# A change to a kernel

A Trainium2 kernel in Tile for eight cores. Each change is traced through the code before it is run; then its result is given, and at the end why.

## The inputs

From the reference program:

~~~python
kernel_name = 'mk_vit_tower_postln_d1_tok_img256_r4_887709'
~~~

The reference program's inputs, by name, type and shape, before any split over the cores:

~~~text
x: bfloat16 [4, 64, 128, 64]
L0_tok_W: bfloat16 [64, 1152]
L0_attn_Wq: bfloat16 [64, 64]
L0_attn_bq: bfloat16 [64]
L0_attn_Wk: bfloat16 [64, 64]
L0_attn_bk: bfloat16 [64]
L0_attn_Wv: bfloat16 [64, 64]
L0_attn_bv: bfloat16 [64]
L0_ffn_Wq_pk: bfloat16 [64, 512]
L0_ffn_pk_keys: bfloat16 [2, 64, 8, 32]
L0_ffn_Wq: bfloat16 [64, 512]
L0_ffn_keys_table: bfloat16 [32768, 64]
L0_ffn_values_table: bfloat16 [32768, 64]
L0_ffn_Wo: bfloat16 [512, 64]
~~~

## The kernel

This version passes the check below.

~~~python
import numpy as np
import ml_dtypes
import concourse.bass as bass
from concourse import mybir
DT = mybir.dt
A = mybir.AluOpType
AF = mybir.ActivationFunctionType
AX = mybir.AxisListType
F32, F16, BF = DT.float32, DT.float16, DT.bfloat16
NEG = -1e30
EPS_SEL = 2.0 ** -10
CUT = 40.0
ALL = ("core_a", "core_b", "hbm")
RG = [list(range(8))]
def input_shard_spec():
    return {
        "x": (("core_a", "core_b"), None, None, None),
        "L0_ffn_pk_keys": (None, None, ALL, None),
        "L0_ffn_Wq": (None, ALL),
        "L0_ffn_keys_table": (ALL, None),
        "L0_ffn_values_table": (ALL, None),
        "L0_ffn_Wo": (ALL, None),
    }
def _consts():
    k = np.arange(9)[:, None]
    p = np.arange(16)[None]
    ang = 2 * np.pi * k * p / 16
    dft = np.concatenate([np.cos(ang), -np.sin(ang)]) / 4.0
    dft[np.abs(dft) < 1e-12] = 0.0
    i = np.arange(128)
    ident = np.eye(128, dtype=np.float32)
    m_qk = np.where(i[None, :] <= i[:, None], 0.0, NEG)
    m_kq = np.where(i[:, None] <= i[None, :], 0.0, NEG)
    sq = np.concatenate([ident, m_qk, m_kq], axis=1).astype(ml_dtypes.bfloat16)
    off = np.stack([np.full(128, NEG), np.zeros(128)]).astype(np.float32)
    return dft.astype(np.float16), sq, off
def kernel(tc, ins, outs):
    nc = tc.nc
    V, S, G, PE = nc.vector, nc.scalar, nc.gpsimd, nc.tensor
    dft_np, sq_np, off_np = _consts()
    dft_d = nc.inline_tensor(dft_np, name="c_dft")
    sq_d = nc.inline_tensor(sq_np, name="c_sq")
    off_d = nc.inline_tensor(off_np, name="c_off")
    pid = nc.partition_id()
    half = pid % 2
    from contextlib import ExitStack
    with ExitStack() as st:
        cp = st.enter_context(tc.tile_pool(name="const", bufs=1))
        wp = st.enter_context(tc.tile_pool(name="work", bufs=2))
        psx = st.enter_context(tc.tile_pool(name="psx", bufs=3, space=bass.MemoryType.PSUM))
        psm = st.enter_context(tc.tile_pool(name="psm", bufs=3, space=bass.MemoryType.PSUM))
        psk = st.enter_context(tc.tile_pool(name="psk", bufs=2, space=bass.MemoryType.PSUM))
        pso = psm
        def ptile(name):
            return psm.tile([128, 512], F32, name=name, tag="m")
        xf = cp.tile([128, 72, 64], BF, name="xf")
        wtok = cp.tile([18, 64, 2, 64], BF, name="wtok")
        dft = cp.tile([18, 16], F16, name="dft")
        x = ins["x"]
        nc.sync.dma_start(out=wtok[:, :, 0, :], in_=ins["L0_tok_W"].rearrange("d (q c) -> q d c", c=64))
        nc.scalar.dma_start(out=dft[:], in_=dft_d[:, :])
        nc.sync.dma_start(out=xf[0:64, :, :], in_=x[0, :, 0:72, :])
        nc.sync.dma_start(out=xf[64:128, 0:64, :], in_=x[0, :, 64:128, :])
        sq = cp.tile([128, 384], BF, name="sq")
        nc.scalar.dma_start(out=sq[:], in_=sq_d[:, :])
        ident, m_qk, m_kq = sq[:, 0:128], sq[:, 128:256], sq[:, 256:384]
        wqa = cp.tile([128, 64], BF, name="wqa")
        wka = cp.tile([128, 64], BF, name="wka")
        wva = cp.tile([128, 65], BF, name="wva")
        for t in (wqa, wka, wva):
            V.memset(t[:], 0.0)
        V.memset(wva[64:65, 64:65], 1.0)
        for t, w, b in ((wqa, "Wq", "bq"), (wka, "Wk", "bk"), (wva, "Wv", "bv")):
            nc.scalar.dma_start(out=t[0:64, 0:64], in_=ins["L0_attn_" + w][:, :])
        for t, w, b in ((wqa, "Wq", "bq"), (wka, "Wk", "bk"), (wva, "Wv", "bv")):
            nc.sync.dma_start(out=t[64:65, 0:64], in_=ins["L0_attn_" + b][:].unsqueeze(0))
        kin = cp.tile([128, 64], BF, name="kin")
        V.memset(kin[:], 0.0)
        for p in range(2):
            nc.sync.dma_start(out=kin[64 * p:64 * p + 64, 32 * p:32 * p + 32],
                              in_=ins["L0_ffn_pk_keys"][p, :, 0, :])
        offv = cp.tile([128, 1], F32, name="offv")
        nc.sync.dma_start(out=offv[:], in_=off_d[bass.ds(half, 1), :].rearrange("a p -> p a"))
        wx = cp.tile([64, 128], BF, name="wx")
        for p in range(2):
            nc.sync.dma_start(out=wx[:, p * 32:p * 32 + 32],
                              in_=ins["L0_ffn_Wq_pk"][:, bass.ds(pid * 32 + p * 256, 32)])
        nc.sync.dma_start(out=wx[:, 64:128], in_=ins["L0_ffn_Wq"][:, :])
        wo = cp.tile([128, 64], BF, name="wo")
        V.memset(wo[64:128, :], 0.0)
        nc.sync.dma_start(out=wo[0:64, :], in_=ins["L0_ffn_Wo"][:, :])
        tab = cp.tile([128, 32, 128], BF, name="tab")
        nc.sync.dma_start(out=tab[:, :, 0:64], in_=ins["L0_ffn_values_table"].rearrange("(c p) d -> p c d", p=128))
        nc.sync.dma_start(out=tab[:, :, 64:128], in_=ins["L0_ffn_keys_table"].rearrange("(c p) d -> p c d", p=128))
        wz = cp.tile([128, 512], BF, name="wz")
        V.memset(wz[:], 0.0)
        ones = cp.tile([128, 128], BF, name="ones")
        V.memset(ones[:], 1.0)
        act0 = cp.tile([128, 1], F32, name="act0")
        S.activation(act0[:], wz[:, 0:1], AF.Exp)
        ps_w = ptile("ps_w")
        for i in range(16):
            PE.matmul(ps_w[:], wz[:, 0:128], wz[:], start=True, stop=True)
        h0s = cp.tile([128, 1024], F16, name="h0s")
        V.memset(h0s[64:128, :], 1.0)
        q1 = cp.tile([128, 512], F16, name="q1")
        V.memset(q1[64:128, :], 0.0)
        k1 = cp.tile([128, 1024], F16, name="k1")
        V.memset(k1[64:128, :], 1.0)
        neghalf = cp.tile([128, 4], F32, name="neghalf")
        G.memset(neghalf[:], -0.5)
        kaug = cp.tile([128, 64, 64], BF, name="kaug")
        kaf = kaug[:].rearrange("q a b -> q (a b)")
        G.memset(kaf[64:128, :], 1.0)
        qg = [cp.tile([128, 512], F16, name=f"qg{i}") for i in range(3)]
        for t in qg:
            G.memset(t[64:128, :], 0.0)
        vt = [cp.tile([128, 512], BF, name=f"vt{i}") for i in range(2)]
        for t in vt:
            G.memset(t[64:128, :], 0.0)
        qa = cp.tile([128, 4096], F16, name="qa")
        kx = cp.tile([128, 4096], F16, name="kx")
        vwa = cp.tile([128, 32, 65], F16, name="vwa")
        kbd = cp.tile([128, 128], BF, name="kbd")
        G.memset(kbd[:], 0.0)
        G.memset(vwa[:, :, 64:65], 1.0)
        G.memset(qa[0:64, :], 0.0)
        G.memset(kx[0:64, :], 1.0)
        ps_ma = psx.tile([128, 32, 16], F32, name="ps_ma", tag="x")
        ps_mb = psx.tile([128, 32, 16], F32, name="ps_mb", tag="x")
        for g in range(4):
            gs = slice(g * 16, g * 16 + 16)
            V.tensor_copy(wtok[:, gs, 1, :], wtok[:, gs, 0, :])
            for d in range(g * 16, g * 16 + 16):
                PE.matmul((ps_ma if d < 32 else ps_mb)[:, d % 32, :], wtok[:, d, :, :].rearrange("q u c -> q (u c)"), dft[:],
                          start=True, stop=True)
        m16 = cp.tile([128, 16, 64], F16, name="m16")
        S.copy(m16[:, :, 0:32], ps_ma[:].rearrange("q d p -> q p d"))
        V.tensor_copy(m16[:, :, 32:64], ps_mb[:].rearrange("q d p -> q p d"))
        V.tensor_copy(xf[64:128, 64:72, :], xf[64:128, 63:64, :].broadcast_to([64, 8, 64]))
        xv = xf[:].rearrange("q (n p) v -> q n p v", p=8)
        ps_l, ps_u = ptile("ps_l"), ptile("ps_u")
        for p in range(16):
            n0, pp = (0, p) if p < 8 else (1, p - 8)
            for u, ps in ((0, ps_l), (1, ps_u)):
                PE.matmul(ps[0:64, :], m16[64 * u:64 * u + 64, p, :],
                          xv[64 * u:64 * u + 64, n0:n0 + 8, pp, :].rearrange("q n v -> q v n"),
                          start=(p == 0), stop=(p == 15))
        h0v = h0s[0:64, :].rearrange("q (h v n) -> q h v n", h=2, n=16)
        for hf in range(2):
            vs = bass.ds(half * 32, 32) if hf == 0 else bass.ds(32 - half * 32, 32)
            for u, ps in ((0, ps_l), (1, ps_u)):
                src = ps[0:64, :].rearrange("q (v n) -> q v n", n=8)[:, vs, :]
                dst = h0v[:, hf, :, 8 * u:8 * u + 8]
                V.tensor_copy(dst, src)
        ps = ptile("ps_kt")
        PE.matmul(ps[0:64, 0:128], kin[:], ident, start=True, stop=True)
        S.copy(kbd[0:64, :], ps[0:64, 0:128])
        G.tensor_copy(kaug[0:32, :, :], kbd[0:32, 0:64].unsqueeze(1).broadcast_to([32, 64, 64]))
        G.tensor_copy(kaug[32:64, :, :], kbd[32:64, 64:128].unsqueeze(2).broadcast_to([32, 64, 64]))
        ps = ptile("ps_q")
        PE.matmul(ps[0:64, :], wqa[:], h0s[:, 0:512], start=True, stop=True)
        S.mul(q1[0:64, :], ps[0:64, :], 0.125)
        for i in range(2):
            ps = psx.tile([128, 512], F32, name="ps_k", tag="x")
            PE.matmul(ps[0:64, :], wka[:], h0s[:, i * 512:i * 512 + 512], start=True, stop=True)
            (S.copy if i else V.tensor_copy)(k1[0:64, i * 512:i * 512 + 512], ps[0:64, :])
        v1 = cp.tile([128, 8, 65], F16, name="v1")
        h0t = cp.tile([128, 4, 64], F32, name="h0t")
        def layernorm(z, out_of, n):
            st6 = wp.tile([128, 4, 6], F32, name="st6", tag="st6")
            mv = wp.tile([128, 4, 2], F32, name="mv", tag="mv")
            rstd = wp.tile([128, 4], F32, name="rstd", tag="rstd")
            for i in range(n):
                V.bn_stats(st6[:, i, :], z[:, i, :])
            for i in range(n):
                V.bn_aggr(mv[:, i, :], st6[:, i, :])
            V.tensor_scalar(rstd[:, 0:n], mv[:, 0:n, 1], 1e-5, None, A.add)
            G.tensor_tensor(out=rstd[:, 0:n], in0=rstd[:, 0:n], in1=neghalf[:, 0:n], op=A.pow)
            yield
            for i in range(n):
                V.tensor_scalar(out_of(i), z[:, i, :], mv[:, i, 0:1], rstd[:, i:i + 1], A.subtract, A.mult)
        hall = [cp.tile([64, 8, 256], F16, name=f"hall{i}") for i in range(2)]
        def attn1(hq):
            c0, tiles = 256 * hq, (2 * hq, 2 * hq + 1)
            mx = cp.tile([128, 2, 2], F32, name=f"mx1{hq}")
            for k, i in enumerate(tiles):
                w = (i + 1) * 128
                ps = psx.tile([128, 512], F32, name="ps_s", tag="x")
                PE.matmul(ps[:, w - 128:w], ident, m_qk, start=True, stop=True)
                PE.matmul(ps[:, 0:w], q1[:, i * 128:i * 128 + 128], k1[:, 0:w], start=False, stop=True, skip_group_check=True)
                V.tensor_reduce(mx[:, k, 0:1], ps[:, 0:w], axis=AX.X, op=A.max)
                ps = psx.tile([128, 512], F32, name="ps_s", tag="x")
                PE.matmul(ps[:], q1[:, i * 128:i * 128 + 128], k1[:, 512:1024], start=True, stop=True)
                V.tensor_reduce(mx[:, k, 1:2], ps[:], axis=AX.X, op=A.max)
            yield
            mxo = cp.tile([128, 2], F32, name=f"mxo1{hq}")
            V.scalar_tensor_tensor(out=mxo[:], in0=mx[:, :, 1], scalar=offv[:, 0:1], in1=mx[:, :, 0], op0=A.add, op1=A.max)
            nmx = cp.tile([128, 2], BF, name=f"nmx1{hq}")
            V.tensor_scalar(nmx[:], mxo[:], -1.0, None, A.mult)
            ps = ptile("ps_row")
            for k in range(2):
                PE.matmul(ps[64:65, k * 128:k * 128 + 128], nmx[:, k:k + 1], ident, start=True, stop=True)
            S.copy(q1[64:65, c0:c0 + 256], ps[64:65, 0:256])
            yield
            groups = [(4, 5), (6, 7), (0, 1), (2, 3)][:3 + hq]
            probs = []
            for grp in groups:
                ps = ptile("ps_st")
                pt = wp.tile([128, 512], F16, name="pt", tag="pt", bufs=6)
                off = 0
                for kb in grp:
                    lo = max(kb * 128 - c0, 0) if kb < 4 else 0
                    diag = kb in tiles
                    n = 256 - lo
                    if diag:
                        PE.matmul(ps[:, off:off + 128], ident, m_kq, start=True, stop=True)
                    PE.matmul(ps[:, off:off + n], k1[:, kb * 128:kb * 128 + 128], q1[:, c0 + lo:c0 + 256],
                              start=not diag, stop=True, skip_group_check=True)
                    probs.append((kb, lo, off, pt))
                    off += n
                S.activation(pt[:, 0:off], ps[:, 0:off], AF.Exp, bias=(offv[:, 0:1] if grp[0] >= 4 else 0.0))
            yield
            po = pso.tile([128, 2, 65], F32, name="po1", tag="m")
            first = True
            for kb, lo, o, pt in probs:
                for k in range(lo // 128, 2):
                    PE.matmul(po[:, k, :], pt[:, o + k * 128 - lo:o + k * 128 - lo + 128], v1[:, kb, :],
                              start=first, stop=True, skip_group_check=True)
                    first = False
            yield
            rs = cp.tile([128, 2], F32, name=f"rs1{hq}")
            V.reciprocal(rs[:], po[:, :, 64])
            z1 = cp.tile([128, 2, 64], F32, name=f"z1{hq}")
            for k in range(2):
                V.scalar_tensor_tensor(out=z1[:, k, :], in0=po[:, k, 0:64], scalar=rs[:, k:k + 1], in1=h0t[:, tiles[k], :],
                                       op0=A.mult, op1=A.add)
            h16 = cp.tile([128, 2, 64], F16, name=f"h16{hq}")
            for _ in layernorm(z1[:], lambda k: h16[:, k, :], 2):
                pass
            yield
            ht = cp.tile([64, 256], F16, name=f"ht{hq}")
            ps = ptile("ps_ht")
            for k in range(2):
                PE.matmul(ps[0:64, k * 128:k * 128 + 128], h16[:, k, :], ident, start=True, stop=True)
            V.tensor_copy(ht[:], ps[0:64, 0:256])
            with tc.collective(replica_groups=RG, shared_outs=[hall[hq][:]], sems=1) as cc:
                (recv,) = cc.sems
                cc.remote_dma_broadcast_einops(hall[hq][:], ht[:], remote_sem=recv, repeat="R p f -> S p R f")
                cc.wait_inc(recv, 16, acquire=[hall[hq][:]])
            yield
        def values1():
            for g in range(2):
                ps = ptile("ps_v")
                pv = ps[:, 0:260].rearrange("q (a b) -> q a b", b=65)
                for i in range(4):
                    t = g * 4 + i
                    PE.matmul(pv[:, i, :], h0s[:, t * 128:t * 128 + 128], wva[:], start=True, stop=True)
                S.copy(v1[:, g * 4:g * 4 + 4, :], pv)
            ps = ptile("ps_h0t")
            ph = ps[:, 0:256].rearrange("q (a b) -> q a b", b=64)
            for i in range(4):
                PE.matmul(ph[:, i, :], h0s[0:64, i * 128:i * 128 + 128], ident[0:64, 0:64], start=True, stop=True)
            S.copy(h0t[:], ph)
        ET = mybir.EngineType
        a0, a1 = attn1(0), attn1(1)
        pe_order = ExitStack()
        pe_order.enter_context(tc.manual_schedule(engines={ET.PE}))
        next(a0)
        values1()
        next(a0)
        next(a0)
        next(a0)
        next(a0)
        next(a1)
        next(a0)
        next(a1)
        next(a1)
        wx_s = cp.tile([64, 128], BF, name="wx_s")
        V.tensor_copy(wx_s[:, 0:64], wx[:, 0:64])
        V.tensor_scalar(wx_s[:, 64:128], wx[:, 64:128], 0.125, None, A.mult)
        part = cp.tile([128, 4, 512], F16, name="part")
        hres = cp.tile([64, 4, 128], F16, name="hres")
        zbs, rzs = {}, {}
        crow = nc.dram_tensor("crow", [8, 8, 128], F16)
        mrow = nc.dram_tensor("mrow", [16, 4, 128], F16)
        zrow = nc.dram_tensor("zrow", [8, 4, 128], F32)
        def front(r, i0=0, n=4):
            qr = qg[r % 3]
            if i0 == 0:
                rzs[r] = wp.tile([128, 4], F32, name="rz", tag="rz", bufs=4)
            ca, cb = i0 * 128, (i0 + n) * 128
            ps = ptile("ps_qp")
            for c in range(ca, cb, 256):
                PE.matmul(ps[:, c:c + 256], wx_s[:], hall[c // 256][:, r, :], start=True, stop=True)
            yield
            S.copy(qr[0:64, ca:cb], ps[0:64, ca:cb])
            S.copy(qa[64:128, r * 512 + ca:r * 512 + cb], ps[64:128, ca:cb])
            yield
            ps = ptile("ps_s2")
            for i in range(n):
                c0 = (i0 + i) * 128
                PE.matmul(ps[:, i * 128:i * 128 + 128], qr[:, c0:c0 + 128], kbd[:], start=True, stop=True)
            yield
            sv = ps[:].rearrange("q (a b) -> q a b", b=128)
            if r > 0:
                ss = wp.tile([128, 4, 128], F32, name="ss", tag="ss")
                S.copy(ss[:], sv)
                sv = ss[:]
                yield
            t16 = wp.tile([128, 4, 2, 16], F32, name="t16", tag="t16")
            for i in range(n):
                src = [sv[:, i, p * 64:p * 64 + 64] for p in range(2)]
                s2 = [wp.tile([128, 64], F32, name="s2", tag="s2", bufs=8) for _ in range(2)]
                for p in range(2):
                    V.max(t16[:, i, p, 0:8], src[p])
                for p in range(2):
                    V.match_replace(s2[p][:], in_to_replace=t16[:, i, p, 0:8], in_values=src[p], imm_value=-3e38)
                for p in range(2):
                    V.max(t16[:, i, p, 8:16], s2[p][:])
                yield
            cand = wp.tile([128, 4, 60], F32, name="cand", tag="cand")
            off = 0
            for a0, a1, nb in ((0, 1, 16), (1, 4, 8), (4, 8, 3), (8, 16, 1)):
                na = a1 - a0
                V.tensor_tensor(out=cand[:, 0:n, off:off + na * nb].rearrange("q i (a b) -> q i a b", b=nb),
                                in0=t16[:, 0:n, 1, 0:nb].unsqueeze(2).broadcast_to([128, n, na, nb]),
                                in1=t16[:, 0:n, 0, a0:a1].unsqueeze(3).broadcast_to([128, n, na, nb]), op=A.add)
                off += na * nb
            yield
            f16_ = wp.tile([128, 4, 16], F32, name="f16_", tag="f16_")
            for i in range(0, n, 2):
                c2 = [wp.tile([128, 60], F32, name="c2", tag="c2", bufs=4) for _ in range(2)]
                for k in range(2):
                    V.max(f16_[:, i + k, 0:8], cand[:, i + k, :])
                for k in range(2):
                    V.match_replace(c2[k][:], in_to_replace=f16_[:, i + k, 0:8], in_values=cand[:, i + k, :], imm_value=-3e38)
                for k in range(2):
                    V.max(f16_[:, i + k, 8:16], c2[k][:])
                yield
            cc_ = wp.tile([128, 4], F32, name="cc_", tag="cc_")
            chl = wp.tile([128, 2, 4], F16, name="chl", tag="chl")
            V.scalar_tensor_tensor(out=cc_[:, 0:n], in0=f16_[:, 0:n, 0], scalar=EPS_SEL - CUT, in1=f16_[:, 0:n, 15],
                                   op0=A.add, op1=A.max)
            V.tensor_scalar(cc_[:, 0:n], cc_[:, 0:n], -1.0, EPS_SEL, A.mult, A.add)
            V.tensor_copy(chl[:, 0, 0:n], cc_[:, 0:n])
            V.tensor_tensor(out=f16_[:, 0:n], in0=f16_[:, 0:n], in1=cc_[:, 0:n].unsqueeze(2).broadcast_to([128, n, 16]), op=A.add)
            V.tensor_tensor(out=chl[:, 1, 0:n], in0=cc_[:, 0:n], in1=chl[:, 0, 0:n], op=A.subtract)
            if r > 1:
                nc.sync.dma_start(out=crow[r].rearrange("a p -> p a"), in_=chl[:].rearrange("p h i -> p (h i)"))
                nc.sync.dma_start(out=qr[64:66, :], in_=crow[r].rearrange("(h i) p -> h (i p)", h=2))
            else:
                ps = ptile("ps_c")
                for i in range(n):
                    PE.matmul(ps[64:66, i * 128:i * 128 + 128], chl[:, :, i], ident, start=True, stop=True)
                yield
                S.copy(qr[64:66, i0 * 128:(i0 + n) * 128], ps[64:66, 0:n * 128])
            yield
            ez = wp.tile([128, 4, 16], BF, name="ez", tag="ez")
            S.activation(ez[:, 0:n], f16_[:, 0:n], AF.Exp)
            yield
            rz = rzs[r]
            V.tensor_reduce(rz[:, i0:i0 + n], ez[:, 0:n], axis=AX.X, op=A.add)
            V.reciprocal(rz[:, i0:i0 + n], rz[:, i0:i0 + n])
            nc.sync.dma_start(out=zrow[r, i0:i0 + n, :].rearrange("a p -> p a"), in_=rz[:, i0:i0 + n])
            if i0 + n == 4:
                zb = wp.tile([128, 512], F32, name="zb", tag="zb", bufs=3)
                nc.sync.dma_start(out=zb[:], in_=zrow[r].rearrange("a p -> (a p)").unsqueeze(0).broadcast_to([128, 512]))
                zbs[r] = zb
            yield
        def values(r):
            ps = ptile("ps_vw")
            pw = ps[:, 0:256].rearrange("q (a b) -> q a b", b=64)
            for i in range(4):
                PE.matmul(pw[:, i, :], vt[r % 2][:, i * 128:i * 128 + 128], wo[:], start=True, stop=True)
            yield
            V.tensor_tensor(out=vwa[:, r * 4:r * 4 + 4, 0:64], in0=pw,
                            in1=rzs.pop(r)[:].unsqueeze(2).broadcast_to([128, 4, 64]), op=A.mult)
            yield
        oas = {}
        def attn(r, kr):
            diag = kr == r
            k0, q0 = kr * 512, r * 512
            mx = wp.tile([128, 4], F32, name="mx", tag="mx")
            pend = []
            for i in range(4):
                q = qa[:, q0 + i * 128:q0 + i * 128 + 128]
                w = (i + 1) * 128 if diag else 512
                ps = ptile("ps_s")
                if diag:
                    PE.matmul(ps[:, w - 128:w], ident, m_qk, start=True, stop=True)
                PE.matmul(ps[:, 0:w], q, kx[:, k0:k0 + w], start=not diag, stop=True, skip_group_check=True)
                if pend:
                    V.tensor_reduce(*pend.pop(), axis=AX.X, op=A.max)
                pend.append((mx[:, i:i + 1], ps[:, 0:w]))
                yield
            V.tensor_reduce(*pend.pop(), axis=AX.X, op=A.max)
            nmx = wp.tile([128, 4], F16, name="nmx", tag="nmx")
            merge = diag and r % 2 == 1
            if merge:
                V.tensor_scalar(nmx[:], mx[:], -1.0, 0.0, A.mult, A.min)
            else:
                V.tensor_scalar(nmx[:], mx[:], -1.0, None, A.mult)
            yield
            p0 = 32 if diag else 0
            if r == 7 and diag:
                ps = ptile("ps_row")
                for i in range(4):
                    PE.matmul(ps[p0:p0 + 1, i * 128:i * 128 + 128], nmx[:, i:i + 1], ident, start=True, stop=True)
                yield
                S.copy(qa[p0:p0 + 1, q0:q0 + 512], ps[p0:p0 + 1, :])
            else:
                m = mrow[r + 8 * diag]
                nc.sync.dma_start(out=m.rearrange("a p -> p a"), in_=nmx[:])
                nc.sync.dma_start(out=qa[p0:p0 + 1, q0:q0 + 512], in_=m.rearrange("a p -> (a p)").unsqueeze(0))
                yield
            yield "gate"
            if merge:
                fa = wp.tile([128, 4], F32, name="fa", tag="fa")
                S.activation(fa[:], nmx[:], AF.Exp)
            po = pso.tile([128, 4, 65], F32, name="po", tag="m")
            def pv():
                kb, lo, pt = pend.pop(0)
                for i in range(lo // 128, 4):
                    PE.matmul(po[:, i, :], pt[:, i * 128:i * 128 + 128], vwa[:, kr * 4 + kb, :],
                              start=(kb == 0 and i == 0), stop=True, skip_group_check=True)
            for kb in range(4):
                lo = kb * 128 if diag else 0
                ps = ptile("ps_st")
                if diag:
                    PE.matmul(ps[:, lo:lo + 128], ident, m_kq, start=True, stop=True)
                PE.matmul(ps[:, lo:512], kx[:, k0 + kb * 128:k0 + kb * 128 + 128], qa[:, q0 + lo:q0 + 512],
                          start=not diag, stop=True, skip_group_check=True)
                if pend:
                    pv()
                pt = wp.tile([128, 512], F16, name="pt", tag="pt", bufs=6)
                S.activation(pt[:, lo:512], ps[:, lo:512], AF.Exp)
                pend.append((kb, lo, pt))
                yield "st"
            pv()
            if merge:
                oa = oas.pop(r)
                V.tensor_tensor(out=oa[:], in0=oa[:], in1=fa[:].unsqueeze(2).broadcast_to([128, 4, 65]), op=A.mult)
            yield "st"
            if not diag:
                oa = cp.tile([128, 4, 65], F32, name=f"oa{r}")
                V.tensor_copy(oa[:], po[:])
                oas[r] = oa
                yield
                return
            src = po
            if merge:
                src = wp.tile([128, 4, 65], F32, name="om", tag="om")
                V.tensor_tensor(out=src[:], in0=po[:], in1=oa[:], op=A.add)
            rs = wp.tile([128, 4], F32, name="rs", tag="rs")
            V.reciprocal(rs[:], src[:, :, 64])
            V.tensor_tensor(out=part[:, r // 2, (r % 2) * 256:(r % 2) * 256 + 256].rearrange("q (a b) -> q a b", b=64),
                            in0=src[:, :, 0:64], in1=rs[:].unsqueeze(2).broadcast_to([128, 4, 64]), op=A.mult)
            if r % 2:
                exchs.append(exchange(r // 2))
            yield
        def exchange(g):
            prc = wp.tile([128, 8, 64], F16, name="prc", tag="prc")
            with tc.collective(replica_groups=RG, shared_outs=[prc[:]], sems=1) as cc:
                (recv,) = cc.sems
                cc.remote_dma_broadcast_einops(prc[:], part[:, g, :].rearrange("p (s f) -> p s f", f=64),
                                               remote_sem=recv, rearrange="R p S f -> S p R f")
                cc.wait_inc(recv, 16, acquire=[prc[:]])
            for _ in range(5):
                yield
            ps = ptile("ps_y")
            PE.matmul(ps[:, 0:64], hres[:, g, :], ident[0:64, 0:64], start=True, stop=False)
            for h in range(8):
                PE.matmul(ps[:, 0:64], ident, prc[:, h, :], start=False, stop=(h == 7))
            yield
            y = wp.tile([128, 64], BF, name="y", tag="y")
            for _ in layernorm(ps[:, 0:64].unsqueeze(1), lambda i: y[:], 1):
                yield
                yield
                yield
            yall = wp.tile([128, 8, 64], BF, name="yall", tag="yall")
            with tc.collective(replica_groups=RG, shared_outs=[yall[:]], sems=1) as cc:
                (recv,) = cc.sems
                cc.remote_dma_broadcast_einops(yall[:], y[:], remote_sem=recv, repeat="R p f -> S p R f")
                cc.wait_inc(recv, 16, acquire=[yall[:]])
            nc.sync.dma_start(out=outs[0][g, :, :].rearrange("(t p) d -> p t d", p=128), in_=yall[:])
            yield
        units = [(0, h * 256, 256, list(range(4 * k, 4 * k + 4))) for h in range(2) for k in range(8)]
        units += [(r, 0, 512, [2 * k, 2 * k + 1]) for r in range(1, 8) for k in range(16)]
        NU = len(units)
        f0 = front(0, 0, 2)
        f1 = front(0, 2, 2)
        for _ in range(4):
            next(f0)
        next(a1)
        for _ in range(4):
            next(f0)
        next(a1)
        next(a1)
        for _ in f0:
            pass
        for _ in range(3):
            next(f1)
        pe_order.close()
        fronts, attns, exchs, ret = [], [], [], []
        kvs, left = {}, {r: 16 for r in range(8)}
        es, bs = {}, {}
        def is_pool(t):
            return t >= 3 and (t % 2 == 0 or t % 32 == 7) and t < NU - 3
        def advance(queue):
            while queue:
                try:
                    return next(queue[0])
                except StopIteration:
                    queue.pop(0)
        ready = {}
        def advance_attn():
            advance(attns)
            for g in attns[1:2]:
                if ready.get(g) != "gate":
                    ready[g] = next(g, "gate")
        def xpart(t, h):
            r, lo, n, chunks = units[t]
            xs = psx.tile([128, 512], F32, name="xs", tag="x")
            cs = chunks[h * len(chunks) // 2:(h + 1) * len(chunks) // 2]
            for k, j in enumerate(cs):
                PE.matmul(xs[:, k * n:k * n + n], kaf[:, j * 128:j * 128 + 128], qg[r % 3][:, lo:lo + n],
                          start=True, stop=True)
            return xs
        def retrieve(t, w):
            r, lo, n, chunks = units[t]
            if r not in kvs:
                kvs[r] = psk.tile([128, 512], F32, name="kv", tag="kv")
            for k, j in enumerate(chunks):
                first, last = left[r] == 16 and k == 0, k == len(chunks) - 1 and left[r] == 1
                PE.matmul(kvs[r][:, lo:lo + n], tab[:, j, :], w[:, k * n:k * n + n], start=first, stop=last,
                          skip_group_check=True)
            left[r] -= 1
            if left[r] == 0:
                kv = kvs.pop(r)
                zb = zbs.pop(r)
                V.tensor_tensor(out=kx[64:128, r * 512:r * 512 + 512], in0=kv[64:128, :], in1=zb[64:128, :], op=A.mult)
                S.copy(vt[r % 2][0:64, :], kv[0:64, :])
                attns.append(values(r))
                if r < 7 and r % 2 == 0:
                    attns.append(attn(r + 1, r))
                attns.append(attn(r, r))
        with tc.manual_schedule(engines={ET.SP}):
            xn = [xpart(0, 0), xpart(0, 1)]
            for t in range(NU + 12):
                xc = xn
                if t < NU:
                    e = wp.tile([128, 1024], BF, name="e", tag="e", bufs=10)
                    es[t] = e
                if t + 1 < NU:
                    xn = [xpart(t + 1, 0)]
                if t < NU:
                    for h in range(2):
                        S.activation(e[:, h * 512:h * 512 + 512], xc[h][:], AF.Exp)
                if t + 1 < NU:
                    xn.append(xpart(t + 1, 1))
                for item in [i for i in ret if i[0] <= t]:
                    ret.remove(item)
                    retrieve(*item[1:])
                if t - 1 in es:
                    b = wp.tile([128, 1024], BF, name="b", tag="b", bufs=8)
                    V.tensor_scalar(b[:], es[t - 1][:], 1.0, None, A.is_ge)
                    bs[t - 1] = b
                for d in (1, 2):
                    if t - d in bs and is_pool(t - d) == (d == 1):
                        w = wp.tile([128, 1024], BF, name="w", tag="w", bufs=8)
                        (G if d == 1 else V).tensor_tensor(out=w[:], in0=bs.pop(t - d)[:], in1=es.pop(t - d)[:], op=A.mult)
                        u0 = (t - d) // 16 * 16
                        ret.append((max(t + (6 if d == 1 else 3), u0), t - d, w))
                if t == 40:
                    hcat = cp.tile([64, 2, 2048], F16, name="hcat")
                    for b in range(2):
                        V.tensor_copy(hcat[:, b, :], hall[b][:].rearrange("q r c -> q (r c)"))
                    tile_off = (pid // 4) * 256 + (pid % 4) // 2 * 2048 + (pid % 2) * 128
                    for g in range(4):
                        V.tensor_copy(hres[:, g, :], hcat[:].rearrange("q b c -> q (b c)")[:, bass.ds(tile_off + g * 512, 128)])
                if t == 0:
                    fronts.append(f1)
                    fronts.append(front(1))
                elif t % 16 == 10 and t // 16 + 2 < 8:
                    fronts.append(front(t // 16 + 2))
                advance(fronts)
                if t < 12:
                    advance(fronts)
                advance_attn()
                advance(exchs)
            while attns or exchs:
                advance(attns)
                advance(exchs)
~~~

## The check

Each version is built for the chip and then run in the instruction-level simulator with its race detector on. The run must end, and the outputs must be finite and agree with the reference within bounds. A version can fail by a data race, a semaphore race, a deadlock, NaN or inf, wrong values, a read of memory that it has not written, or a refusal by the build. The simulator fills memory that was never written with NaN and refuses most reads of bytes that still belong to an earlier tile. Tile gives a tile its slot at its first write; tiles of one tag take their slots in the order in which the code first writes them, while other ready work may be reordered; a deadlock over slots is found when the kernel is built. The race detector takes semaphore waits and drains, with what follows from them, as order. Queue order serves between TensorE's matmuls and transposes, except in the row-tile case below; on another engine it does not order a compute instruction's write after an earlier compute instruction's read, whatever the distance. It also counts as data races, when nothing orders them, two engines on one PSUM bank and 32-partition quadrant, reads included; two matmuls from different row tiles of one tiling mode into one bank and quadrant; and two Pool instructions in which different Q7 cores both read or both write the same 16 partitions, the cores being counted from each operand's start partition. A wait on an engine's compute instruction covers its earlier compute instructions. Most reads of SBUF or PSUM bytes last written under another tensor's name are refused, padding included.

## Change 1, to the kernel above

~~~diff
--- before.py
+++ after.py
@@ -499,8 +499,6 @@
         next(a1)
         for _ in f0:
             pass
-        for _ in range(3):
-            next(f1)
         pe_order.close()
         fronts, attns, exchs, ret = [], [], [], []
         kvs, left = {}, {r: 16 for r in range(8)}
@@ -545,10 +543,14 @@
                 if r < 7 and r % 2 == 0:
                     attns.append(attn(r + 1, r))
                 attns.append(attn(r, r))
-        with tc.manual_schedule(engines={ET.SP}):
+        with ExitStack() as sched:
+            sched.enter_context(tc.manual_schedule(engines={ET.SP, ET.PE}))
             xn = [xpart(0, 0), xpart(0, 1)]
             for t in range(NU + 12):
                 xc = xn
+                if t == 7:
+                    sched.close()
+                    sched.enter_context(tc.manual_schedule(engines={ET.SP}))
                 if t < NU:
                     e = wp.tile([128, 1024], BF, name="e", tag="e", bufs=10)
                     es[t] = e
@@ -579,13 +581,18 @@
                     tile_off = (pid // 4) * 256 + (pid % 4) // 2 * 2048 + (pid % 2) * 128
                     for g in range(4):
                         V.tensor_copy(hres[:, g, :], hcat[:].rearrange("q b c -> q (b c)")[:, bass.ds(tile_off + g * 512, 128)])
-                if t == 0:
+                if 2 <= t <= 6:
+                    fronts.append(f1)
+                    for _ in range((2, 2, 2, 2, 1)[t - 2]):
+                        advance(fronts)
+                    fronts.clear()
+                if t == 7:
                     fronts.append(f1)
                     fronts.append(front(1))
                 elif t % 16 == 10 and t // 16 + 2 < 8:
                     fronts.append(front(t // 16 + 2))
                 advance(fronts)
-                if t < 12:
+                if t < 15:
                     advance(fronts)
                 advance_attn()
                 advance(exchs)
~~~

### Trace

1. The hunks in order.
 - Hunk 1 removes `for _ in range(3): next(f1)`. The first three steps of `f1` (tag "m" PSUM tiles `ps_qp` and `ps_s2`, plus `qg[0]`/`qa` columns 256..511) leave the `pe_order` section.
 - Hunk 2 wraps the loop in `ExitStack() as sched` with manual order on SP and PE. At t=7 it closes this and enters SP alone.
 - Hunk 3 steps `f1` by 2,2,2,2,1 in t=2..6, then calls `fronts.clear()`. It queues `f1` and `front(1)` at t=7 instead of t=0.
 - Hunk 3 also changes `if t < 12` to `if t < 15`.

2. Are all 512 columns of `qg[0]` written before their first read? The yields of `front(0, 2, 2)` are:
 - 1 after `ps_qp`, 2 after the two `S.copy`, 3 after `ps_s2`;
 - no `ss` step, as r=0;
 - 4 and 5 for the two `V.max` tiles, 6 after `cand`, 7 for the one pass of `range(0, n, 2)`;
 - 8 after the `ps_c` matmuls, 9 after `S.copy(qr[64:66, ...])`, 10 after `ez`, 11 after `rz`/`zb`.

 The calls in t=2..6 sum to 9, so the copy into rows 64:66 is traced at t=6. The `advance(fronts)` after `clear()` finds an empty list and adds none. Units 0..7 have lo=0 and units 8..15 have lo=256. The first read of columns 256..511 is `xpart(8, 0)`, called at t=7 by `xn = [xpart(t + 1, 0)]`, one trip after the write. There is no trip to spare, but the order is right.

3. Does `clear()` lose the generator? `f1` is a name outside the list, suspended rather than exhausted after 9 of 11 yields. It is appended again at t=7, so nothing is dropped.

4. Is `front(1)` finished with `qg[1]` in time? Unit 16 is the first with r=1, and `xpart(16, 0)` is called at t=15, ahead of that trip's `advance(fronts)`. Trips t=7..14 make two advances each, 16 in all. `f1` takes two (yields 10 and 11). The next call meets StopIteration, pops it and steps `front(1)`.
 - `front(1)` yields: 1 qp, 2 copies, 3 s2, 4 ss, 5..8, 9 cand, 10 and 11, 12 `ps_c`, 13 the copy to rows 64:66, 14 ez, 15 rz.
 - It gets 14 advances by t=14, one more than the 13 needed. With the old bound 12 it would have missed; `if t < 15` supplies the margin.

5. The later fronts are shifted too. `front(2)` is appended at t=10.
 - At t=15 `front(1)` makes yield 15. At t=16 it ends and `front(2)` makes yield 1. Its row DMA, yield 12, is traced at t=27; `xpart(32, 0)` reads at t=31.
 - `front(2)` makes yield 14 at t=29. `front(3)` runs from t=30, with yield 12 at t=41 against a read at t=47. Its write to `qg[0]` at t=31 follows the last r=0 `xpart`, traced at t=14.
 - `front(4)` starts at t=44, with yield 12 at t=55 against t=63, and ends at t=57. `front(5)`, appended at t=58, starts fresh, so the shift is gone.

6. Are `zbs[0]` and `rzs[0]` present when popped? `f1`'s last step, which stores `zbs[0]`, is at t=7. Unit 15 is not pool: its `w` comes at t=17 and its retrieve at t=20. Unit 14 is pool: `w` at t=15, retrieve at t=21. So `left[0]` reaches 0 at t=21. `zbs[1]` is stored at t=15 and popped at t=37 (unit 30: 31+6). `rzs[0]` was created by `f0`, which sets it at i0=0. No KeyError arises.

7. Do more than three "m" tiles live at once, which could deadlock the slots? In t=2..20 `attns` and `exchs` are empty. `f1`/`front(1)`/`front(2)` hold one tile at a time: `ps_qp` over 1→2, `ps_s2` over 3→5 for `f1` (3→4 for r>0), `ps_c` over one step.
 - `front(2)` holds its tiles over t=16→17 and t=18→19, before attention starts at t=21.
 - `front(3)` now holds over t=30→31 and t=32→33. Attention is: t=21 values(0) and A1 of `attn(1, 0)`; t=23 A3 and the first step of `attn(0, 0)`; t=27 gate; t=28 first `ps_st`; t=29 `attn(0, 0)` reaches its gate.
 - At t=30 the live tiles are `ps_qp`, `po` and one `ps_st`: three. At t=32 they are `ps_s2` and `po`. At t=33 the front's tile is copied out, then `po`.
 - Without a front, t=24 has A's pending tile, its new one and B's pending one: three.

8. `front(4)` holds over t=44→45 and 46→47. `attn(1, 1)` starts at t=40, so t=44 is its fifth step, which reduces its last `ps_s`: two live tiles. At t=46 it yields its gate. The limit of three holds in these trips.

9. Can fixed PE order in t=0..6 close a cycle? Each PE instruction then follows code order, so it blocks only if it needs something traced later. `xs` has three slots: `xpart(0,0)`, `(0,1)`, `(1,0)`; the fourth, `(1,1)`, is traced after both `S.activation` reads of unit 0. `retrieve` first runs at t=5 for unit 0, whose `w` was traced at t=2. `f1`'s first matmul at t=2 reads `hall[1]`, whose collective was traced by the sixth `next(a1)`, with its source `ht` before it. No backward need was found; a PE stall there costs time only.

10. Is closing and re-entering the stack at t=7 sound? `ExitStack.close()` empties the stack, which accepts new contexts afterwards, and the outer `with` closes the last. The close stands before `xpart(8, 0)`. SP stays in manual order, and its DMAs keep their producers traced earlier (`crow` write before read, `zrow` both halves before `zb`). What the builder does at such a boundary is not printed, though a close followed by a new entry already stands at `pe_order.close()`.

11. New races? Only the trace position of existing instructions and the fixed PE order in t=0..6 change. `f1` writes `qg[0]` columns 256..511 while `xpart` reads 0..255: disjoint bytes. The Trainium skill's PSUM page forbids two engines on one bank and quadrant together; each "m" tile has its own bank and its writer and reader are linked by that tile's dependency. No operand or shape is new.

12. Weighing: the riskiest accesses are `xpart(8, 0)` and `xpart(16, 0)`, closed by the tuple `(2, 2, 2, 2, 1)` and by `if t < 15`, with zero and one step to spare. Slot counts stay at three or below in the trips that steps 7 and 8 trace. The remaining doubt is the builder's handling of the combined manual order. The forecast is a pass.

Verdict before the run: it passes the check (chance of passing: 88 in 100).

### Result

The version passed the check.

## Why change 1 passed

A near version produced NaN or inf:

~~~text
concourse.bass_interp.WorkerFailure: Worker process crashed during simulation: 1 (exit code 1), 2 (exit code 1), 3 (exit code 1), 4 (exit code 1), 5 (exit code 1), 6 (exit code 1), 7 (exit code 1), 8 (exit code 1)
Worker 1 raised bass_rust.NonfiniteError: kx_198 has 16286 nonfinite elements, 24.8504638671875%
(The other workers' errors are in this exception's `raised`, and on stderr.)
~~~

From that version to this one:

~~~diff
--- before.py
+++ after.py
@@ -584,5 +584,5 @@
                 if 2 <= t <= 6:
                     fronts.append(f1)
-                    for _ in range((2, 2, 2, 1, 1)[t - 2]):
+                    for _ in range((2, 2, 2, 2, 1)[t - 2]):
                         advance(fronts)
                     fronts.clear()
~~~

The tightest point is rows 64:66, columns 256..511, of `qg[0]`. `S.copy(qr[64:66, ...])` stands in `f1`'s ninth step. `xpart(8, 0)`, called at t=7 ahead of that trip's `advance(fronts)`, is the first retrieval matmul to read those columns. The tuple `(2, 2, 2, 2, 1)` sums to 9, so the copy is traced at t=6. Tile takes its dependencies from code order, so the matmul waits for the copy.

The near version's `(2, 2, 2, 1, 1)` sums to 8. The copy then falls at t=7, after both `xpart(8, 0)` and `xpart(8, 1)`. It becomes a write after a read, and unit 8 reads the zeros of `G.memset(t[64:128, :], 0.0)`. With the offsets missing, `AF.Exp` runs on unshifted scores, so unit 8's weights come out too large. `retrieve` sums them, and `V.tensor_tensor(out=kx[64:128, ...])` stores the product in `kx`, an F16 tile with a narrower range than the BF weights and the F32 sum. The message names `kx` alone.

The message fits: unit 8 has lo=256 and n=256, and 64 rows × 256 columns is 16384 elements, against 16286 nonfinite. The percentage implies 65536 elements, which the message does not explain. The deciding rule, dependencies by traced order, comes from the code's order and Tile's behaviour, not from a skill page.

On a chip. No chip run of this version is shown, and a pass in the simulator leaves that open.

The trace in hindsight. Step 2 decided it: it counted 9 yields by t=6 against the read at t=7, with no trip to spare, and the near version, one step short, went nonfinite.

Step 2 also says "The first read of columns 256..511 is `xpart(8, 0)`". That is false: `f1`'s own `ps_s2` matmul reads `qr[:, c0:c0 + 128]` in its third step, traced at t=3. It meets the memset zeros in rows 64:66 and zero rows of `kbd`, so it needs no offset.

The counts of steps 4 to 8 hold on recount. Step 10 rested on unprinted builder behaviour at the section boundary; the pass settles that for this build, as it does step 9's search for a cycle.

To carry over. When a generator's steps are moved among loop trips, count its yields up to the step that writes a buffer, and check that this step is traced before the first call that needs its values. A buffer preset by memset gives no unwritten-read error when the count is one short.
